# Single-block phase: four quarter-size row buffers in place of two, with the per-block aux loads moved from the sync queue to the gpsimd queue

A Trainium2 kernel in raw Bass, reviewed for correctness before it was run.

## The reference

~~~python
import numpy as np
import jax
import jax.numpy as jnp
def _softmax(x, axis=-1):
    return jax.nn.softmax(x, axis=axis)
def _gelu(x):
    return jax.nn.gelu(x, approximate=True)
def _silu(x):
    return jax.nn.silu(x)
def _sigmoid(x):
    return jax.nn.sigmoid(x)
def _layernorm(x, axis=-1, eps=1e-05):
    m = jnp.mean(x, axis=axis, keepdims=True)
    v = jnp.var(x, axis=axis, keepdims=True)
    return (x - m) / jnp.sqrt(v + eps)
def _scatter_add(tgt, idx, src, axis=0):
    return tgt.at[idx].add(src)
def _segment_sum(src, seg, n):
    return jax.ops.segment_sum(src, seg, n)
kernel_name = 'mk_seq_preln_d1_jaxref_r4_f75eec'
def setup_inputs(seed: int=0):
    np.random.seed(seed)
    _w = jnp.asarray
    def _L0_attn_setup():
        import jax, jax.numpy as jnp
        import numpy as np
        D_IN = 256
        D_OUT = 256
        key = jax.random.key(seed)
        kx, kq, kk, kv = jax.random.split(key, 4)
        x = jax.random.normal(kx, (4, 512, D_IN), dtype=jnp.float32)
        s = 1.0 / np.sqrt(D_IN)
        Wq = jax.random.uniform(kq, (D_IN, D_OUT), jnp.float32, -s, s)
        Wk = jax.random.uniform(kk, (D_IN, D_OUT), jnp.float32, -s, s)
        Wv = jax.random.uniform(kv, (D_IN, D_OUT), jnp.float32, -s, s)
        return {'x': x, 'Wq': Wq, 'Wk': Wk, 'Wv': Wv}
    _L0_attn_in = _L0_attn_setup()
    def _L0_ffn_setup():
        import jax, jax.numpy as jnp
        import numpy as np
        B, S, H = (2, 512, 256)
        E_ROUTED = 8
        TOP_K = 2
        I = 512
        key = jax.random.key(seed)
        ks = jax.random.split(key, 9)
        s = 0.02
        return {'x': jax.random.normal(ks[0], (B, S, H), dtype=jnp.float32), 'shared_gate': jax.random.normal(ks[1], (I, H), dtype=jnp.float32) * s, 'shared_up': jax.random.normal(ks[2], (I, H), dtype=jnp.float32) * s, 'shared_down': jax.random.normal(ks[3], (H, I), dtype=jnp.float32) * s, 'gate_w': jax.random.normal(ks[4], (E_ROUTED, H, I), dtype=jnp.float32) * s, 'up_w': jax.random.normal(ks[5], (E_ROUTED, H, I), dtype=jnp.float32) * s, 'down_w': jax.random.normal(ks[6], (E_ROUTED, I, H), dtype=jnp.float32) * s, 'router_w': jax.random.normal(ks[7], (E_ROUTED, H), dtype=jnp.float32) * s, 'routing_bias': jnp.zeros((E_ROUTED,), dtype=jnp.float32)}
    _L0_ffn_in = _L0_ffn_setup()
    _d = {'L0_attn_x': _L0_attn_in['x'], 'L0_attn_Wq': _L0_attn_in['Wq'], 'L0_attn_Wk': _L0_attn_in['Wk'], 'L0_attn_Wv': _L0_attn_in['Wv'], 'L0_ffn_shared_gate': _L0_ffn_in['shared_gate'], 'L0_ffn_shared_up': _L0_ffn_in['shared_up'], 'L0_ffn_shared_down': _L0_ffn_in['shared_down'], 'L0_ffn_gate_w': _L0_ffn_in['gate_w'], 'L0_ffn_up_w': _L0_ffn_in['up_w'], 'L0_ffn_down_w': _L0_ffn_in['down_w'], 'L0_ffn_router_w': _L0_ffn_in['router_w'], 'L0_ffn_routing_bias': _L0_ffn_in['routing_bias']}
    _x0 = _d['L0_attn_x']
    _d['L0_attn_x'] = jax.random.normal(jax.random.fold_in(jax.random.key(seed), 1), (8, 512, 256), dtype=_x0.dtype)
    del _x0
    return _d
def reference(L0_attn_x, L0_attn_Wq, L0_attn_Wk, L0_attn_Wv, L0_ffn_shared_gate, L0_ffn_shared_up, L0_ffn_shared_down, L0_ffn_gate_w, L0_ffn_up_w, L0_ffn_down_w, L0_ffn_router_w, L0_ffn_routing_bias):
    def _L0_attn_ref(x, Wq, Wk, Wv):
        import jax, jax.numpy as jnp
        import numpy as np
        D_IN = 256
        D_OUT = 256
        n = x.shape[1]
        q = jnp.einsum('bnd,de->bne', x, Wq)
        k = jnp.einsum('bnd,de->bne', x, Wk)
        v = jnp.einsum('bnd,de->bne', x, Wv)
        scores = jnp.einsum('bqe,bke->bqk', q, k)
        causal = jnp.tril(jnp.ones((n, n), dtype=bool))
        scores = jnp.where(causal, scores, -jnp.inf)
        attn = jax.nn.softmax(scores / jnp.sqrt(jnp.float32(k.shape[-1])), axis=-1)
        return jnp.einsum('bqk,bke->bqe', attn, v)
    def _L0_ffn_ref(x, shared_gate, shared_up, shared_down, gate_w, up_w, down_w, router_w, routing_bias):
        import jax, jax.numpy as jnp
        import numpy as np
        B, S, H = (2, 512, 256)
        E_ROUTED = 8
        TOP_K = 2
        I = 512
        b, s, h = x.shape
        shared = jnp.einsum('bsi,hi->bsh', jax.nn.silu(jnp.einsum('bsh,ih->bsi', x, shared_gate)) * jnp.einsum('bsh,ih->bsi', x, shared_up), shared_down)
        logits = jnp.einsum('bsh,eh->bse', x, router_w) + routing_bias
        probs = jax.nn.sigmoid(logits)
        scores, indices = jax.lax.top_k(probs, TOP_K)
        scores = scores / jnp.sum(scores, axis=-1, keepdims=True)
        t = b * s
        xf = x.reshape(t, h)
        idx = indices.reshape(t, TOP_K)
        sc = scores.reshape(t, TOP_K)
        w = jnp.zeros((t, E_ROUTED), dtype=x.dtype)
        w = w.at[jnp.arange(t)[:, None], idx].add(sc)
        g = jax.nn.silu(jnp.einsum('th,ehi->tei', xf, gate_w))
        u = jnp.einsum('th,ehi->tei', xf, up_w)
        combined = jnp.einsum('tei,eih,te->th', g * u, down_w, w)
        return shared + combined.reshape(b, s, h)
    x = L0_attn_x
    x = x + _L0_attn_ref(_layernorm(x, axis=-1), L0_attn_Wq, L0_attn_Wk, L0_attn_Wv)
    x = x + _L0_ffn_ref(_layernorm(x, axis=-1), L0_ffn_shared_gate, L0_ffn_shared_up, L0_ffn_shared_down, L0_ffn_gate_w, L0_ffn_up_w, L0_ffn_down_w, L0_ffn_router_w, L0_ffn_routing_bias)
    return x
_drawn_inputs = setup_inputs
def setup_inputs(seed=0):
    import zlib
    import numpy as np
    out = dict(_drawn_inputs(seed))
    spreads = {'L0_ffn_routing_bias': (0.0, 0.8)}
    factors = {'L0_ffn_gate_w': 3.398,
     'L0_ffn_up_w': 3.355,
     'L0_ffn_down_w': 3.355,
     'L0_ffn_router_w': 3.923,
     'L0_ffn_shared_gate': 2.858,
     'L0_ffn_shared_up': 2.692,
     'L0_ffn_shared_down': 2.703}
    for name, (base, spread) in spreads.items():
        noise = np.random.default_rng([zlib.crc32(name.encode()), seed]).standard_normal(out[name].shape)
        drawn = base * np.exp(spread * noise) if base else spread * noise
        out[name] = jnp.asarray(drawn.astype(out[name].dtype))
    for name, factor in factors.items():
        out[name] = (out[name] * factor).astype(out[name].dtype)
    return out
~~~

## The kernel before

This version passed the check below.

Parts that the change does not touch are left out, as marked.

~~~python
from contextlib import ExitStack
import concourse.bass as bass
from concourse import mybir
F32 = mybir.dt.float32
F16 = mybir.dt.float16
BF16 = mybir.dt.bfloat16
I32 = mybir.dt.int32
ALU = mybir.AluOpType
ACT = mybir.ActivationFunctionType
X = mybir.AxisListType.X
ds = bass.ds
P = 128
B, S, D = 8, 512, 256
T = B * S
E, TOPK, I = 8, 2, 512
NB = S // P
KD = D // P
KI = I // P
NP = NB * (NB + 1) // 2
TT = 256
BLOCKS = (TOPK * T - E) // P + E
PAIRS = (TOPK * T // P - E) // 2
SINGLES = BLOCKS - 2 * PAIRS
TAB = PAIRS + SINGLES
EPS = 1e-5
WS = 16.0
NEG = -1e30
FAR = float(1 << 20)
MAT = KD * I
WJ = 3 * MAT
CH = WJ // 4
CHUNKS = 4
REG = T + P
SPARE = E * REG
ROWS = (E + 1) * REG
RW = 2 * D + 2 * (1 + E)
RC = RW // 2
SHARED = T // TT
FFN0 = SHARED + PAIRS
assert PAIRS % 2 == 0 and SINGLES % 2 == 1
def wait(eng, sem, value):
    if isinstance(value, int) and value <= 0:
        return
    eng.wait_ge(sem, value)
def gate(eng, sem, value, passed):
    if isinstance(value, int) and value <= 0:
        return
    eng.wait_ge(sem, value)
    eng.sem_inc(passed, 1)
class Chain:
    def __init__(self, eng, sem, per, run):
        self.eng, self.sem, self.per, self.run, self.k = eng, sem, per, run, 0
    def then(self, ins):
        ins.then_inc(self.sem, 1)
        self.k += 1
        assert self.k <= self.per
        return ins
    def last(self):
        self.eng.wait_ge(self.sem, self.run * self.per + self.k)
def build(nc, x, wq_t, wk_t, wv, w_all, router, bias, out):
    with ExitStack() as ctx:
        ctx.enter_context(nc.allow_low_precision(reason="sums of whole numbers below 2^24, written as int32"))
        def sb(name, width, dt):
            return ctx.enter_context(nc.sbuf_tensor(name, [P, width], dt))
        def sem(name):
            return ctx.enter_context(nc.semaphore(name))
        rows = nc.dram_tensor("rows", [ROWS, RC], I32, kind="Internal").ap()
        w = sb("w", (E + 1) * 2 * WJ, F16)
        x1 = sb("x1", B * NB * D, F32)
        wm = sb("wm", 2 * KD * D, F16)
        wvs = sb("wvs", 2 * KD * D, F16)
        rw = sb("rw", 2 * KD * E, F16)
        biases = sb("biases", NB * E, F32)
        xn32 = sb("xn32", NB * D, F32)
        xnrow = sb("xnrow", 2 * NB * D, F16)
        tt = sb("tt", 2 * KD * S, F16)
        v = sb("v", 2 * NB * D, F16)
        xnt = sb("xnt", 2 * KD * S, F16)
        p32 = sb("p32", 2 * S, F32)
        phl = sb("phl", 4 * S, F16)
        ptr = sb("ptr", 2 * NP * P, F16)
        xrow = [sb(f"xrow{k}", NB * RW, F16) for k in range(2)]
        xn2t = sb("xn2t", 2 * KD * S, F16)
        th = sb("th", 2 * 2 * TT, F32)
        h = sb("h", 2 * KI * TT, F16)
        wst = sb("wst", 2 * CH, F32)
        ident = sb("ident", P, BF16)
        maskb = sb("maskb", P, BF16)
        tri = sb("tri", P, F16)
        ones = sb("ones", P, F16)
        halves = sb("halves", NB, F32)
        eidx = sb("eidx", E, F32)
# ... lines 93 to 114 left out
        rden = sb("rden", NB, F32)
        mask = sb("mask", NB * E, F16)
        msum = sb("msum", E, F32)
        cum = sb("cum", E, F32)
        cumh = sb("cumh", E, F16)
        pos = sb("pos", NB * E, F32)
        pm = sb("pm", TOPK * NB * E, F32)
# ... lines 122 to 126 left out
        tneg = sb("tneg", TAB, F32)
        xt = xn2t
        aux_b = xn32
        ht = v
        ysb = p32
# ... lines 132 to 135 left out
        bank = [ctx.enter_context(nc.psum_tensor(f"bank{i}", [P, 512], F32)) for i in range(8)]
        YB = (bank[4], bank[5])
        G, U, Y = [bank[0], bank[2]], [bank[1], bank[3]], bank[4]
        PT0, PT1, PT2 = bank[5], bank[6], bank[7]
        T_BANK, V_BANK, S_BANK, PV_BANK = (PT0, PT1), (PT2, U[1]), (G[1], PT0, PT1, PT2), (PT1, PT2)
        PX_BANK = PT0
# ... lines 142 to 163 left out
        xnt_in = sem("xnt_in")
        xn2t_in = sem("xn2t_in")
        xrow_in = sem("xrow_in")
        t_mm, t_hi, t_lo = sem("t_mm"), sem("t_hi"), sem("t_lo")
        v_mm, v_hi, v_lo = sem("v_mm"), sem("v_hi"), sem("v_lo")
        s_mm = sem("s_mm")
        s_max, s_nm = sem("s_max"), sem("s_nm")
        s_exp, p_hi, p_lo = sem("s_exp"), sem("p_hi"), sem("p_lo")
        pt_in = [sem(f"pt_in{q}") for q in range(NB)]
        pv_mm = sem("pv_mm")
        sum_dve = sem("sum_dve")
        x1_put = sem("x1_put")
        lg_mm, lg_read = sem("lg_mm"), sem("lg_read")
        r_exp, r_dve = sem("r_exp"), sem("r_dve")
        px_mm, px_dve = sem("px_mm"), sem("px_dve")
        sidx_rdy = sem("sidx_rdy")
        rows_in = sem("rows_in")
        cnt_mm = sem("cnt_mm")
        tab, tab2 = sem("tab"), sem("tab2")
        tio_rdy = sem("tio_rdy")
        gu_mm = sem("gu_mm")
        f_tanh, f_sg, f_h, f_hi, f_lo = sem("f_tanh"), sem("f_sg"), sem("f_h"), sem("f_hi"), sem("f_lo")
        dn_mm = sem("dn_mm")
        y_read = sem("y_read")
        xt_in = [sem("xt_in0"), sem("xt_in1")]
        ax_in = [sem("ax_in0"), sem("ax_in1")]
        aux_b_in, now_put = sem("aux_b_in"), sem("now_put")
        ht_in = [sem("ht_in0"), sem("ht_in1")]
        y_out = sem("y_out")
        out_done = sem("out_done")
        sp_past, pool_past, dve_past, act_past = (sem(f"{n}_past") for n in ("sp", "pool", "dve", "act"))
        R_STEPS = 13
        LN1_STEPS, LN2_STEPS = 7, 6
        T_STEPS, T2_STEPS = 19, 16
        ZERO_ROWS, ROWS_PER = 16, TOPK * NB * 16
        R_MASK = 7
        AW = 2 * (1 + E)
        def at(q):
            return q * (q + 1) // 2
        P32_AT, PHL_AT = (0, P, 4 * P, 0), (0, 8 * P, 2 * P, 8 * P)
        def blk(t3):
            return t3.rearrange("p (n d) -> p n d", n=NB)
        def w_ap(j, part, off, n):
            return w[:, ds(j * (2 * WJ) + (part * WJ + off), n)]
        PASSES = ((0, 0), (0, 1), (1, 0))
        block = ctx.enter_context(nc.Block())
        @block.sync
        def _(sp):
            sp.dma_start(x1[:, 0:NB * D].rearrange("p (n d) -> p n d", n=NB),
# ... lines 213 to 222 left out
            def w_load(chunk, slot):
                gate(sp, w_lo, chunk - 1, sp_past)
                sp.dma_start(wst[:, slot * CH:(slot + 1) * CH],
                             w_all[:, ds(chunk * CH, CH)]).then_inc(w_in[slot], 16)
            w_load(0, 0)
            w_load(1, 1)
# ... lines 229 to 242 left out
            def out_base(b):
                gate(sp, y_read, 2 * b + 2, sp_past)
                sp.dma_start(out[ds(b * S, S), :].rearrange("(n p) d -> p n d", p=P),
                             blk(x1[:, ds(b * (NB * D), NB * D)])).then_inc(out_done, 16)
            def xn2_transpose(b, par, last=False):
                if last:
                    sp.wait_ge(s_mm, NB * B)
                else:
                    gate(sp, gu_mm, 4 * b, sp_past)
                dst = xnt if last else xn2t
                for h2 in range(2):
                    gate(sp, xn2_lo, b * 2 + (h2 + 1), sp_past)
# ... lines 255 to 259 left out
            def batch(b, par, first=False, final=False):
# ... lines 261 to 271 left out
                if first:
                    for later in (2, 3, 4):
                        x_load(later, x_early)
                elif par and not final:
                    sp.dma_start(blk(x1[:, ds(b * (NB * D // 2) + 9 * (NB * D // 2), NB * D)]),
                                 x[ds(b * (S // 2) + 9 * (S // 2), S), :].rearrange("(n p) d -> p n d", p=P)
                                 ).then_inc(x_late, 16)
                if not first and not final:
                    xn_transpose(b + 1)
                w_load(g + 2, 0)
                w_load(g + 3, 1)
                if first:
                    sp.wait_ge(rows_in, ZERO_ROWS)
                xn2_transpose(b, par, last=final)
                if not first:
                    out_base(b - 1)
            batch(0, 0, first=True)
            with sp.Fori(1, B - 2, 2) as b:
                for s in range(2):
                    batch(b + s, (1 + s) % 2)
            batch(B - 1, (B - 1) % 2, final=True)
            def free_rows(read):
                gate(sp, gu_mm, read, sp_past)
            def free_aux(used):
                gate(sp, y_out, used, sp_past)
            def load_tile(n, slot, read, used):
                row = sp.value_load(start_tab[0:1, ds(n, 1)], min_val=0, max_val=ROWS - TT)
                free_rows(read)
                sp.dma_start_transpose(
                    xt[:, slot * 4 * TT:(slot + 1) * 4 * TT].rearrange("p (c r) -> p c r", r=TT),
                    rows[ds(row, TT), 0:D].bitcast(F16)).then_inc(xt_in[slot], 16)
                free_aux(used)
                sp.dma_start(aux[:, slot * AW:(slot + 1) * AW].rearrange("p (a c) -> p a c", a=2),
                             rows[ds(row, TT), D:RC].rearrange("(a p) c -> p a c", p=P)
                             ).then_inc(ax_in[slot], 16)
            def load_block(b, slot):
                row = sp.value_load(start_tab[0:1, ds(b + PAIRS, 1)], min_val=0, max_val=ROWS - P)
                free_rows(b + (2 * FFN0 - 1))
                sp.dma_start_transpose(
                    xt[:, slot * 4 * TT:slot * 4 * TT + 4 * P].rearrange("p (c r) -> p c r", r=P),
                    rows[ds(row, P), 0:D].bitcast(F16)).then_inc(xt_in[slot], 16)
            def load_aux(b):
                row = sp.value_load(start_tab[0:1, ds(b + PAIRS, 1)], min_val=0, max_val=ROWS - P)
                sp.dma_start(aux_b[:, ds(b * (1 + E), 1 + E)],
                             rows[ds(row, P), D:RC].bitcast(F32)).then_inc(aux_b_in, 16)
            def h_transpose(b, slot):
                if not isinstance(b, int) or b > 1:
                    gate(sp, dn_mm, b + (2 * FFN0 - 1), sp_past)
                gate(sp, f_lo, b + (2 * FFN0 + 1), sp_past)
                sp.dma_start_transpose(
                    ht[:, slot * 8 * P:(slot + 1) * 8 * P].rearrange("p (c r) -> p c r", r=P),
                    h[:, slot * 4 * TT:(slot + 1) * 4 * TT]).then_inc(ht_in[slot], 16)
            sp.wait_ge(tab, T_STEPS)
            sp.wait_ge(rows_in, ZERO_ROWS + B * ROWS_PER)
            load_tile(0, 0, 2 * SHARED - 4, 0)
            load_tile(1, 1, 2 * SHARED - 4, 0)
            out_base(B - 1)
            with sp.Fori(2, PAIRS, 2) as n:
                for s in range(2):
                    load_tile(n + s, s, n * 2 + (2 * SHARED - 2 + 2 * s), n * 32 - (32 - 32 * s))
            sp.wait_ge(tab2, T2_STEPS)
            load_block(0, 0)
            load_block(1, 1)
            with sp.Fori(0, SINGLES) as b:
                load_aux(b)
            for b in range(2):
                load_block(b + 2, b)
                h_transpose(b, b)
            with sp.Fori(2, SINGLES - 3, 2) as b:
                for s in range(2):
                    load_block(b + (2 + s), s)
                    h_transpose(b + s, s)
            load_block(SINGLES - 1, 0)
            for b in range(SINGLES - 3, SINGLES):
                h_transpose(b, b % 2)
            sp.wait_ge(y_out, 32 * PAIRS + 16 * SINGLES)
        @block.gpsimd
        def _(pool):
            cc = nc.gpsimd
            steps = [0]
            def const(ins):
                ins.then_inc(c_rdy, 1)
                steps[0] += 1
            def const_wait():
                pool.wait_ge(c_rdy, steps[0])
            const(cc.iota(tokidx[:, :], pattern=[[P, B * NB]], base=0, channel_multiplier=1))
            pool.wait_ge(c_dve, 1)
            cc.iota(xrow[0][:, 0:RW].bitcast(I32)[:, D:D + 1], pattern=[[0, 1]], base=T,
                    channel_multiplier=1).then_inc(c_pad, 1)
            const(cc.memset(ident[:, :], 0.0))
            const(cc.memset(maskb[:, :], 0.0))
            const(cc.memset(tri[:, :], 1.0))
            const(cc.memset(ones[:, :], 1.0))
            const(cc.memset(halves[:, :], -0.5))
            const_wait()
            const(cc.affine_select(out=ident[:, :], in_=ident[:, :], compare_op=ALU.not_equal, fill=1.0,
                                   base=0, pattern=[[-1, P]], channel_multiplier=1))
            const(cc.affine_select(out=maskb[:, :], in_=maskb[:, :], compare_op=ALU.is_ge, fill=NEG,
                                   base=0, pattern=[[-1, P]], channel_multiplier=1))
            const(cc.affine_select(out=tri[:, :], in_=tri[:, :], compare_op=ALU.is_gt, fill=0.0,
                                   base=0, pattern=[[1, P]], channel_multiplier=-1))
            imp = dict(allow_small_or_imprecise_dtypes=True)
            const(cc.iota(eidx[:, :], pattern=[[1, E]], base=0, channel_multiplier=0, **imp))
            const(cc.iota(base[:, :].rearrange("p (n e) -> p n e", n=NB), pattern=[[0, NB], [REG, E]],
                          base=P, channel_multiplier=0, **imp))
            const(cc.iota(tneg[:, 0:PAIRS], pattern=[[-TT, PAIRS]], base=0, channel_multiplier=0, **imp))
            const(cc.iota(tneg[:, PAIRS:TAB], pattern=[[-P, SINGLES]], base=0, channel_multiplier=0, **imp))
            const_wait()
            def rstd_of(i, lns, steps, run, rdy):
                pool.wait_ge(lns, run * steps + 6)
                cc.tensor_tensor(rstd[i][:, :], ve[i][:, :], halves[:, :], ALU.pow).then_inc(rdy, 1)
            def xn_low(b):
                pool.wait_ge(xn_hi, b + 1)
                cc.tensor_tensor(xnrow[:, :].rearrange("p (n c) -> p n c", n=NB)[:, :, D:2 * D], blk(xn32[:, :]),
                                 xnrow[:, :].rearrange("p (n c) -> p n c", n=NB)[:, :, 0:D],
                                 ALU.subtract).then_inc(xn_lo, 1)
            def w_low(g, slot, j, c):
                gate(pool, w_hi, g + 1, pool_past)
                cc.tensor_tensor(w[:, ds(j * (2 * WJ) + (WJ + c * CH), CH)], wst[:, slot * CH:(slot + 1) * CH],
                                 w[:, ds(j * (2 * WJ) + c * CH, CH)], ALU.subtract).then_inc(w_lo, 1)
            def put_idx(b, par):
                if par == 0:
                    pool.wait_ge(rows_in, ZERO_ROWS)
                cc.tensor_copy(xrow[par][:, :].bitcast(I32).rearrange("p (n c) -> p n c", n=NB)[:, :, D],
                               tokidx[:, ds(b * NB, NB)]).then_inc(idx_put, 1)
            def scatter(b, par, k):
                gate(pool, sidx_rdy, b + 1, pool_past)
                gate(pool, xrow_in, b * 16 + 16, pool_past)
                gate(pool, idx_put, b + 1, pool_past)
                for n in range(NB):
                    cc.indirect_dma_start(
                        rows, bass.IndirectOffsetOnAxis(ap=sidx[:, k * NB + n:k * NB + n + 1], axis=0),
                        xrow[par][:, n * RW:(n + 1) * RW].bitcast(I32), None).then_inc(rows_in, 16)
            rstd_of(0, ln1, LN1_STEPS, 0, rstd1_rdy)
            pool.wait_ge(xn_put, 1)
            rstd_of(0, ln1, LN1_STEPS, 1, rstd1_rdy)
            for c in range(2):
                w_low(c, c, 0, c)
            pool.wait_ge(c_dve, 1)
            pool.wait_ge(c_pad, 1)
            cc.dma_start(rows.rearrange("(e r) c -> r e c", e=E + 1)[0:P],
                         xrow[0][:, 0:RW].bitcast(I32).unsqueeze(1).to_broadcast([P, E + 1, RC])
                         ).then_inc(rows_in, 16)
            def batch(b, par, first=False, final=False):
# ... lines 416 to 418 left out
                w_low(g - 2, 0, b, 2)
                if not first and not final:
                    rstd_of(0, ln1, LN1_STEPS, b + 1, rstd1_rdy)
                w_low(g - 1, 1, b, 3)
                if not first and not final:
                    xn_low(b + 1)
                if first:
# ... lines 426 to 433 left out
            batch(0, 0, first=True)
            with pool.Fori(1, B - 2, 2) as b:
                for s in range(2):
                    batch(b + s, (1 + s) % 2)
            batch(B - 1, (B - 1) % 2, final=True)
            w_low(E * CHUNKS + 2, 0, E, 2)
            w_low(E * CHUNKS + 3, 1, E, 3)
            for q in range(NB):
                pool.wait_ge(pt_in[q], 16 * B)
            cc.iota(tio.rearrange("p (t e) -> p t e", t=PAIRS), pattern=[[1, PAIRS], [0, E]],
                    base=0, channel_multiplier=0, **imp).then_inc(tio_rdy, 1)
            put_idx(B - 1, (B - 1) % 2)
            for k in range(TOPK):
                scatter(B - 1, (B - 1) % 2, k)
            def y_add(n, slot, cnt):
                gate(pool, y_read, n + (SHARED + 1), pool_past)
                gate(pool, ax_in[slot], cnt, pool_past)
                gate(pool, y_out, n * 32, pool_past)
                for a in range(2):
                    cc.indirect_dma_start(
                        out, bass.IndirectOffsetOnAxis(
                            ap=aux[:, slot * AW + a * (1 + E):slot * AW + a * (1 + E) + 1], axis=0),
                        ysb[:, (slot * 2 + a) * D:(slot * 2 + a + 1) * D], None,
                        compute_op=ALU.add).then_inc(y_out, 16)
            def y_add_block(b, slot):
                now = aux[:, slot * AW:slot * AW + 1]
                cc.tensor_copy(now, aux_b[:, :].bitcast(I32)[:, ds(b * (1 + E), 1)]).then_inc(now_put, 1)
                gate(pool, now_put, b + 1, pool_past)
                gate(pool, y_read, b + (FFN0 + 1), pool_past)
                gate(pool, y_out, b * 16 + 32 * PAIRS, pool_past)
                cc.indirect_dma_start(
                    out, bass.IndirectOffsetOnAxis(ap=now, axis=0),
                    ysb[:, slot * 2 * D:(slot * 2 + 1) * D], None, compute_op=ALU.add).then_inc(y_out, 16)
            pool.wait_ge(out_done, 16 * B)
            pool.wait_ge(dump_in, 16)
            y_add(0, 0, 16)
            with pool.Fori(1, PAIRS - 1, 2) as n:
                for s in range(2):
                    y_add(n + s, (1 + s) % 2, n * 8 + (8 + 16 * s))
            y_add(PAIRS - 1, 1, 8 * PAIRS)
            pool.wait_ge(aux_b_in, 16 * SINGLES)
            with pool.Fori(0, SINGLES - 1, 2) as b:
                for s in range(2):
                    y_add_block(b + s, s)
            y_add_block(SINGLES - 1, 0)
        @block.scalar
        def _(act):
            a = nc.scalar
            def copy(o, i, scale=1.0):
                return a.activation(o, i, ACT.Copy, scale=scale)
            def w_split(g, slot, cnt, j, c):
                piece = wst[:, slot * CH:(slot + 1) * CH]
                act.wait_ge(w_in[slot], cnt)
                copy(piece, piece, WS).then_inc(w_scaled, 1)
                gate(act, w_scaled, g + 1, act_past)
                copy(w[:, ds(j * (2 * WJ) + c * CH, CH)], piece).then_inc(w_hi, 1)
            def xn_normalise(b):
                gate(act, ln1, b * LN1_STEPS + LN1_STEPS, act_past)
                if isinstance(b, int) and b < 2:
                    wait(act, xn_lo, b)
                else:
                    gate(act, xn2_lo, b * 2 - 2, act_past)
                for i in range(NB):
                    ins = a.activation(xn32[:, i * D:(i + 1) * D], x1[:, ds(b * (NB * D) + i * D, D)],
                                       ACT.Identity, scale=rstd[0][:, i:i + 1], bias=nmr[:, i:i + 1])
                ins.then_inc(xn_put, 1)
            def xn_high(b):
                act.wait_ge(xn_put, b + 1)
                if isinstance(b, int) and b < 2:
                    wait(act, xnt_in, 16 * b)
                else:
                    gate(act, xn2t_in, 32 * b - 32, act_past)
                    act.wait_ge(xrow_in, 16 * b - 16)
# ... lines 507 to 531 left out
            def xn2_high(b, par, h2):
                if h2 == 0:
                    act.wait_ge(xnt_in, 16 * B if isinstance(b, int) and b == B - 1 else 16 * b + 32)
                act.wait_ge(xn2_put, NB * b + 2 * h2 + 2)
                copy(xnrow[:, :].rearrange("p (n c) -> p n c", n=NB)[:, 2 * h2:2 * h2 + 2, 0:D],
                     blk(xn32[:, :])[:, 2 * h2:2 * h2 + 2]).then_inc(xn2_hi, 1)
            def batch(b, par, first=False, final=False):
# ... lines 539 to 548 left out
                if first:
                    xn_normalise(1)
                    xn_high(1)
                else:
                    w_split(b * CHUNKS + 2, 0, 32 * b + 32, b, 2)
                    w_split(b * CHUNKS + 3, 1, 32 * b + 32, b, 3)
                for q in range(NB):
# ... lines 556 to 564 left out
                    a.activation(p32[:, P32_AT[q]:P32_AT[q] + n], sbank[:, 0:n], ACT.Exp,
                                 bias=nm[:, q:q + 1], scale=1.0 / (16.0 * WS),
                                 accum_out=sums[:, q:q + 1]).then_inc(s_exp, 1)
                    if q == NB - 1 and not first:
                        act.wait_ge(lg_read, b)
                        a.activation(ez[:, :], z[:, :], ACT.Exp, scale=-1.0).then_inc(r_exp, 1)
                        tanh(2 * b - 2, 0, inline=True)
                    act.wait_ge(s_exp, NB * b + q + 1)
                    if q == 3:
                        act.wait_ge(pt_in[1], 16 * b + 16)
                    else:
                        wait(act, pt_in[3 if q == 1 else q], 16 * b)
                    copy(phl[:, PHL_AT[q]:PHL_AT[q] + n], p32[:, P32_AT[q]:P32_AT[q] + n]).then_inc(p_hi, 1)
                if not first:
                    split_h(2 * b - 2, 0, inline=True)
                    tanh(2 * b - 2, 1, inline=True)
                if not first and not final:
                    xn_normalise(b + 1)
                if not first:
                    split_h(2 * b - 2, 1, inline=True)
                    tanh(2 * b - 1, 0)
                if not first and not final:
                    xn_high(b + 1)
                if not first:
# ... lines 589 to 599 left out
            batch(0, 0, first=True)
            with act.Fori(1, B - 2, 2) as b:
                for s in range(2):
                    batch(b + s, (1 + s) % 2)
# ... lines 604 to 611 left out
            def y_copy(n, slot, cnt, free):
# ... lines 613 to 620 left out
                ins.then_inc(y_read, 1)
            def tile(n, before=None):
                ffn_half(n + SHARED, 0)
                if before is not None:
                    y_copy(n - 1, *before)
                ffn_half(n + SHARED, 1)
            def block_h(b, slot):
                act.wait_ge(gu_mm, b + (2 * FFN0 + 1))
                act.wait_ge(f_lo, b + (2 * FFN0 - 1))
                a.activation(th[:, slot * 512:(slot + 1) * 512], G[slot][:, :], ACT.Tanh,
                             scale=0.5 / WS).then_inc(f_tanh, 1)
                act.wait_ge(f_h, b + (2 * FFN0 + 1))
                if isinstance(b, int) and b < 2:
                    act.wait_ge(dn_mm, 2 * FFN0)
                else:
                    act.wait_ge(ht_in[slot], b * 8 - 8 * slot)
                copy(h[:, slot * 1024:slot * 1024 + 512], th[:, slot * 512:(slot + 1) * 512]).then_inc(f_hi, 1)
            def y_copy_block(b, slot):
# ... lines 639 to 644 left out
                a.activation(ysb[:, slot * 2 * D:(slot * 2 + 1) * D], YB[slot][:, 0:D], ACT.Copy,
                             scale=aux_b[:, ds(j + b * (1 + E), 1)]).then_inc(y_read, 1)
            act.wait_ge(tab, T_STEPS)
            tile(0)
# ... lines 649 to 654 left out
            tile(n, ((n - 1) % 2, 16 * ((n - 1) // 2 + 1), 32 * (n - 2)))
            act.wait_ge(tab2, T2_STEPS)
            y_copy(n, 1, 8 * PAIRS, 32 * (n - 1))
            block_h(0, 0)
            block_h(1, 1)
            act.wait_ge(aux_b_in, 16 * SINGLES)
            block_h(2, 0)
            y_copy_block(0, 0)
# ... lines 663 to 669 left out
        def _(dve):
# ... lines 671 to 793 left out
            def ln2_put(b, h2):
                if h2 == 0:
                    dve.wait_ge(xn_lo, b + 2 if not isinstance(b, int) or b < B - 1 else B)
                    dve.wait_ge(rstd2_rdy, b + 1)
                for i in (2 * h2, 2 * h2 + 1):
# ... lines 799 to 898 left out
            CF, INC, PREV, VAL, TMP, ONE, STEP, NBL, BASE, USED = (r_(i) for i in range(10))
            CNT = PT2[0:1, 0:E]
# ... lines 901 to 972 left out
        def _(pe):
# ... lines 974 to 984 left out
            def gate_up(t, half, j, moving, shape3, covered=False):
                if not covered:
                    pe.wait_ge(f_h, t * 2 - 2 + half + 1)
                for m, o in enumerate((G[half], U[half])):
                    for i in range(2):
                        dst = o[:, i * TT:(i + 1) * TT]
                        if shape3:
                            dst = dst.rearrange("p (n r) -> p n r", r=P)
# ... lines 993 to 999 left out
            def down(t, j, covered=False):
# ... lines 1001 to 1003 left out
                for half in range(2):
                    pe.wait_ge(f_lo, t * 2 + half + 1)
                    for i in (2 * half, 2 * half + 1):
                        for hs, ws in PASSES:
                            for a in range(2):
                                ins = mm(Y[:, a * D:(a + 1) * D],
                                         h[:, (hs * KI + i) * TT + a * P:(hs * KI + i) * TT + (a + 1) * P],
                                         w_ap(j, ws, 2 * MAT + i * D, D), start=(cnt == 0),
                                         stop=(cnt == 6 * KI - 1), skip_group_check=True)
                                cnt += 1
                    ins.then_inc(dn_mm, 1)
            def logits(r, last=False):
                pe.wait_ge(xn2t_in, r * 32 + 32)
                src, o = (xn4, PT0) if last else (xn24, Y)
                for i in range(NB):
                    cnt = 0
                    for k in range(KD):
                        for xs, ws in PASSES:
                            ins = mm(o[:, i * E:(i + 1) * E], src[:, i, xs * KD + k, :],
                                     rw[:, (ws * KD + k) * E:(ws * KD + k + 1) * E],
                                     start=(cnt == 0), stop=(cnt == 3 * KD - 1))
# ... lines 1025 to 1053 left out
            def batch(b, first=False, final=False):
# ... lines 1055 to 1065 left out
                for m in range(2):
                    if m == 0:
                        wait(pe, x1_put, NB * b)
                    for i in range(2):
                        cnt = 0
                        for k in range(KD):
                            for xs, ws in PASSES:
                                ins = mm(V_BANK[m][:, i * D:(i + 1) * D], xn4[:, 2 * m + i, xs * KD + k, :],
                                         wvs[:, (ws * KD + k) * D:(ws * KD + k + 1) * D],
                                         start=(cnt == 0), stop=(cnt == 3 * KD - 1))
# ... lines 1076 to 1104 left out
                    prefix(b - 1)
                pe.wait_ge(v_lo, 2 * b + 2)
                pe.wait_ge(s_exp, NB * b + 4)
                pv(b)
                if not first:
                    down(ta, 0, covered=True)
                    down(tb, 0)
            batch(0, first=True)
            with pe.Fori(1, B - 1) as b:
                batch(b)
            batch(B - 1, final=True)
            pe.wait_ge(x1_put, NB * B)
            logits(B - 1, last=True)
            ta, tb = SHARED - 2, SHARED - 1
            gate_up(ta, 0, 0, half_batch(xn4, 0), True)
            prefix(B - 1)
            gate_up(ta, 1, 0, half_batch(xn4, 0), True)
            pe.wait_ge(px_dve, 3 * B)
            mm(PT2[:, 0:E], ones[:, :], cumh[:, :], start=True, stop=True).then_inc(cnt_mm, 1)
            gate_up(tb, 0, 0, half_batch(xn4, 1), True)
            down(ta, 0)
            gate_up(tb, 1, 0, half_batch(xn4, 1), True)
            def expert(entry):
                return pe.value_load(w_tab[0:1, ds(entry, 1)], min_val=0, max_val=E)
            def block_gate_up(b, slot):
                j = expert(b + PAIRS)
                pe.wait_ge(xt_in[slot], b * 8 + (8 * PAIRS + 16 - 8 * slot))
                pe.wait_ge(f_h, b + (2 * FFN0 - 1))
                for m, o in enumerate((G[slot], U[slot])):
                    cnt = 0
                    for k in range(KD):
                        for xs, ws in PASSES:
                            c = slot * 8 + xs * KD + k
                            ins = mm(o[:, :], xt[:, c * P:(c + 1) * P], w_ap(j, ws, m * MAT + k * I, I),
                                     start=(cnt == 0), stop=(cnt == 3 * KD - 1))
                            cnt += 1
                ins.then_inc(gu_mm, 1)
            def block_down(b, slot):
                j = expert(b + PAIRS)
                pe.wait_ge(ht_in[slot], b * 8 + (16 - 8 * slot))
                pe.wait_ge(y_read, FFN0 if isinstance(b, int) and b == 0 else b + (FFN0 - 1))
                cnt = 0
                for i in range(KI):
                    for hs, ws in PASSES:
                        c = slot * 8 + hs * KI + i
                        ins = mm(YB[slot][:, 0:D], ht[:, c * P:(c + 1) * P], w_ap(j, ws, 2 * MAT + i * D, D),
                                 start=(cnt == 0), stop=(cnt == 3 * KI - 1))
                        cnt += 1
                ins.then_inc(dn_mm, 1)
            def tile(n, slot, cnt, j, j_before):
                t = n + SHARED
                moving = lambda c: xt[:, (slot * 4 + c) * TT:(slot * 4 + c + 1) * TT]
                pe.wait_ge(xt_in[slot], cnt)
                gate_up(t, 0, j, moving, False)
                down(t - 1, expert(n - 1) if j_before is None else j_before)
                gate_up(t, 1, j, moving, False)
            pe.wait_ge(tab, T_STEPS)
            pe.wait_ge(w_lo, (E + 1) * CHUNKS)
            tile(0, 0, 16, expert(0), 0)
            with pe.Fori(1, PAIRS - 1, 2) as n:
                j = expert(n)
                tile(n, 1, n * 8 + 8, j, None)
                j_next = expert(n + 1)
                tile(n + 1, 0, n * 8 + 24, j_next, j)
            tile(PAIRS - 1, 1, 8 * PAIRS, expert(PAIRS - 1), None)
            pe.wait_ge(tab2, T2_STEPS)
            block_gate_up(0, 0)
            down(FFN0 - 1, expert(PAIRS - 1))
            block_gate_up(1, 1)
            block_gate_up(2, 0)
            block_down(0, 0)
            with pe.Fori(3, SINGLES, 2) as b:
                for s in range(2):
                    block_gate_up(b + s, 1 - s)
                    block_down(b + (s - 2), 1 - s)
            for b in range(SINGLES - 2, SINGLES):
                block_down(b, b % 2)
def kernel(**inputs):
    import numpy as np
    import concourse.bacc as bacc
    from concourse.bass_utils import run_bass_kernel_spmd
    g = lambda n: np.asarray(inputs[n])
    nc = bacc.Bacc("TRN2", target_bir_lowering=False, num_devices=1)
    def up(a):
        return a.reshape(KD, P, I).transpose(1, 0, 2).reshape(P, KD * I)
    def down(a):
        return a.reshape(KI, P, D).transpose(1, 0, 2).reshape(P, KI * D)
    cols = [up(g("L0_ffn_shared_gate").T), up(g("L0_ffn_shared_up").T), down(g("L0_ffn_shared_down").T)]
    for e in range(E):
        cols += [up(g("L0_ffn_gate_w")[e]), up(g("L0_ffn_up_w")[e]), down(g("L0_ffn_down_w")[e])]
    arrays = {
        "x": np.ascontiguousarray(g("L0_attn_x").reshape(T, D)),
        "wq_t": np.ascontiguousarray(g("L0_attn_Wq").T),
        "wk_t": np.ascontiguousarray(g("L0_attn_Wk").T),
        "wv": np.ascontiguousarray(g("L0_attn_Wv")),
        "w_all": np.ascontiguousarray(np.concatenate(cols, axis=1)),
        "router": np.ascontiguousarray(g("L0_ffn_router_w").T),
        "bias": np.ascontiguousarray(g("L0_ffn_routing_bias")),
    }
    aps = {n: nc.dram_tensor(n, a.shape, F32, kind="ExternalInput").ap() for n, a in arrays.items()}
    out = nc.dram_tensor("out", (T + P, D), F32, kind="ExternalOutput").ap()
# ... lines 1206 to 1209 left out
~~~

## The change

The tail of the kernel handles 15 single 128-row expert blocks. The change divides the transposed-row buffer `xt` into four quarters, so the sync engine can fetch rows up to four blocks ahead instead of two. Each quarter gets its own arrival semaphore, and the first two blocks may be fetched as soon as the second-to-last pair tile has been consumed. The small index and weight loads for the blocks move to gpsimd, between the pair tiles' scatter-adds, so they no longer sit on the sync queue ahead of the block transposes.

~~~diff
--- before.py
+++ after.py
@@ -36,9 +36,9 @@
 RW = 2 * D + 2 * (1 + E)
 RC = RW // 2
 SHARED = T // TT
 FFN0 = SHARED + PAIRS
-assert PAIRS % 2 == 0 and SINGLES % 2 == 1
+assert PAIRS % 2 == 0 and SINGLES % 4 == 3 and PAIRS // 2 - 1 <= SINGLES
 def wait(eng, sem, value):
     if isinstance(value, int) and value <= 0:
         return
     eng.wait_ge(sem, value)
@@ -184,9 +184,9 @@
         gu_mm = sem("gu_mm")
         f_tanh, f_sg, f_h, f_hi, f_lo = sem("f_tanh"), sem("f_sg"), sem("f_h"), sem("f_hi"), sem("f_lo")
         dn_mm = sem("dn_mm")
         y_read = sem("y_read")
-        xt_in = [sem("xt_in0"), sem("xt_in1")]
+        xt_in = [sem(f"xt_in{i}") for i in range(4)]
         ax_in = [sem("ax_in0"), sem("ax_in1")]
         aux_b_in, now_put = sem("aux_b_in"), sem("now_put")
         ht_in = [sem("ht_in0"), sem("ht_in1")]
         y_out = sem("y_out")
@@ -303,18 +303,17 @@
                 free_aux(used)
                 sp.dma_start(aux[:, slot * AW:(slot + 1) * AW].rearrange("p (a c) -> p a c", a=2),
                              rows[ds(row, TT), D:RC].rearrange("(a p) c -> p a c", p=P)
                              ).then_inc(ax_in[slot], 16)
-            def load_block(b, slot):
+            def load_block(b, q):
                 row = sp.value_load(start_tab[0:1, ds(b + PAIRS, 1)], min_val=0, max_val=ROWS - P)
-                free_rows(b + (2 * FFN0 - 1))
+                if isinstance(b, int) and b < 4:
+                    free_rows(2 * FFN0 - 2 + 2 * (q // 2))
+                else:
+                    free_rows(b + (2 * FFN0 - 3))
                 sp.dma_start_transpose(
-                    xt[:, slot * 4 * TT:slot * 4 * TT + 4 * P].rearrange("p (c r) -> p c r", r=P),
-                    rows[ds(row, P), 0:D].bitcast(F16)).then_inc(xt_in[slot], 16)
-            def load_aux(b):
-                row = sp.value_load(start_tab[0:1, ds(b + PAIRS, 1)], min_val=0, max_val=ROWS - P)
-                sp.dma_start(aux_b[:, ds(b * (1 + E), 1 + E)],
-                             rows[ds(row, P), D:RC].bitcast(F32)).then_inc(aux_b_in, 16)
+                    xt[:, q * 4 * P:(q + 1) * 4 * P].rearrange("p (c r) -> p c r", r=P),
+                    rows[ds(row, P), 0:D].bitcast(F16)).then_inc(xt_in[q], 16)
             def h_transpose(b, slot):
                 if not isinstance(b, int) or b > 1:
                     gate(sp, dn_mm, b + (2 * FFN0 - 1), sp_past)
                 gate(sp, f_lo, b + (2 * FFN0 + 1), sp_past)
@@ -329,21 +328,18 @@
             with sp.Fori(2, PAIRS, 2) as n:
                 for s in range(2):
                     load_tile(n + s, s, n * 2 + (2 * SHARED - 2 + 2 * s), n * 32 - (32 - 32 * s))
             sp.wait_ge(tab2, T2_STEPS)
-            load_block(0, 0)
-            load_block(1, 1)
-            with sp.Fori(0, SINGLES) as b:
-                load_aux(b)
-            for b in range(2):
-                load_block(b + 2, b)
-                h_transpose(b, b)
-            with sp.Fori(2, SINGLES - 3, 2) as b:
-                for s in range(2):
-                    load_block(b + (2 + s), s)
-                    h_transpose(b + s, s)
-            load_block(SINGLES - 1, 0)
-            for b in range(SINGLES - 3, SINGLES):
+            for b in range(4):
+                load_block(b, b)
+            for b in range(3):
+                h_transpose(b, b % 2)
+                load_block(b + 4, b)
+            with sp.Fori(0, SINGLES // 4 - 1) as i:
+                for s in range(3, 7):
+                    h_transpose(i * 4 + s, s % 2)
+                    load_block(i * 4 + (s + 4), s % 4)
+            for b in range(SINGLES - 4, SINGLES):
                 h_transpose(b, b % 2)
             sp.wait_ge(y_out, 32 * PAIRS + 16 * SINGLES)
         @block.gpsimd
         def _(pool):
@@ -454,8 +450,12 @@
                         out, bass.IndirectOffsetOnAxis(
                             ap=aux[:, slot * AW + a * (1 + E):slot * AW + a * (1 + E) + 1], axis=0),
                         ysb[:, (slot * 2 + a) * D:(slot * 2 + a + 1) * D], None,
                         compute_op=ALU.add).then_inc(y_out, 16)
+            def load_aux(b):
+                row = pool.value_load(start_tab[0:1, ds(b + PAIRS, 1)], min_val=0, max_val=ROWS - P)
+                cc.dma_start(aux_b[:, ds(b * (1 + E), 1 + E)],
+                             rows[ds(row, P), D:RC].bitcast(F32)).then_inc(aux_b_in, 16)
             def y_add_block(b, slot):
                 now = aux[:, slot * AW:slot * AW + 1]
                 cc.tensor_copy(now, aux_b[:, :].bitcast(I32)[:, ds(b * (1 + E), 1)]).then_inc(now_put, 1)
                 gate(pool, now_put, b + 1, pool_past)
@@ -466,11 +466,15 @@
                     ysb[:, slot * 2 * D:(slot * 2 + 1) * D], None, compute_op=ALU.add).then_inc(y_out, 16)
             pool.wait_ge(out_done, 16 * B)
             pool.wait_ge(dump_in, 16)
             y_add(0, 0, 16)
-            with pool.Fori(1, PAIRS - 1, 2) as n:
-                for s in range(2):
-                    y_add(n + s, (1 + s) % 2, n * 8 + (8 + 16 * s))
+            pool.wait_ge(tab2, T2_STEPS)
+            with pool.Fori(1, PAIRS // 2) as i:
+                y_add(i * 2 - 1, 1, i * 16)
+                load_aux(i - 1)
+                y_add(i * 2, 0, i * 16 + 16)
+            for b in range(PAIRS // 2 - 1, SINGLES):
+                load_aux(b)
             y_add(PAIRS - 1, 1, 8 * PAIRS)
             pool.wait_ge(aux_b_in, 16 * SINGLES)
             with pool.Fori(0, SINGLES - 1, 2) as b:
                 for s in range(2):
@@ -1125,17 +1129,19 @@
             down(ta, 0)
             gate_up(tb, 1, 0, half_batch(xn4, 1), True)
             def expert(entry):
                 return pe.value_load(w_tab[0:1, ds(entry, 1)], min_val=0, max_val=E)
-            def block_gate_up(b, slot):
+            def block_gate_up(b, q, before):
+                slot = q % 2
+                cnt = before * 16 + (16 if q > 1 else 16 + 8 * PAIRS)
                 j = expert(b + PAIRS)
-                pe.wait_ge(xt_in[slot], b * 8 + (8 * PAIRS + 16 - 8 * slot))
+                pe.wait_ge(xt_in[q], cnt)
                 pe.wait_ge(f_h, b + (2 * FFN0 - 1))
                 for m, o in enumerate((G[slot], U[slot])):
                     cnt = 0
                     for k in range(KD):
                         for xs, ws in PASSES:
-                            c = slot * 8 + xs * KD + k
+                            c = q * 4 + xs * KD + k
                             ins = mm(o[:, :], xt[:, c * P:(c + 1) * P], w_ap(j, ws, m * MAT + k * I, I),
                                      start=(cnt == 0), stop=(cnt == 3 * KD - 1))
                             cnt += 1
                 ins.then_inc(gu_mm, 1)
@@ -1167,17 +1173,18 @@
                 j_next = expert(n + 1)
                 tile(n + 1, 0, n * 8 + 24, j_next, j)
             tile(PAIRS - 1, 1, 8 * PAIRS, expert(PAIRS - 1), None)
             pe.wait_ge(tab2, T2_STEPS)
-            block_gate_up(0, 0)
+            block_gate_up(0, 0, 0)
             down(FFN0 - 1, expert(PAIRS - 1))
-            block_gate_up(1, 1)
-            block_gate_up(2, 0)
+            block_gate_up(1, 1, 0)
+            block_gate_up(2, 2, 0)
             block_down(0, 0)
-            with pe.Fori(3, SINGLES, 2) as b:
-                for s in range(2):
-                    block_gate_up(b + s, 1 - s)
-                    block_down(b + (s - 2), 1 - s)
+            with pe.Fori(0, SINGLES // 4) as i:
+                for s in range(4):
+                    b = i * 4 + (3 + s)
+                    block_gate_up(b, (3 + s) % 4, i if s == 0 else i + 1)
+                    block_down(b - 2, (1 + s) % 2)
             for b in range(SINGLES - 2, SINGLES):
                 block_down(b, b % 2)
 def kernel(**inputs):
     import numpy as np
~~~

## The check

The check is the build for the chip, then a run in the instruction-level simulator with its race detector on. The run must end, and the outputs must be finite and agree with the reference within bounds. The ways it can end:

A. it passes
B. a data race: two accesses to the same memory (SBUF, PSUM or DRAM) that nothing orders, a PSUM bank conflict among them
C. a semaphore race: a wait that different increments can meet, or an increment or clear that is not ordered with a wait and can change what the wait sees
D. deadlock or hang: instructions wait on each other for ever, whether the build finds the cycle, the simulator stops, or the run times out
E. NaN or inf turns up in an output or on the way
F. wrong values: finite, but they differ from the reference by more than the check allows
G. a read of memory that was never written or still holds another tile's data, or an access out of bounds
H. the build refuses the kernel: no space, an operand or instruction that the hardware rules do not allow, or a check of the builder such as low-precision accumulation
I. the chip stops the program with an error

## The review, before the run

Constants: PAIRS = 28, SINGLES = 15, SHARED = 16, FFN0 = 44. The new assert holds: 15 % 4 = 3 and 13 <= 15.

**xt data (SP writes, PE reads).** A tile slot spans 1024 columns and a quarter 512, so quarters 0 and 1 lie in slot 0 and quarters 2 and 3 in slot 1.
- Blocks 0 and 1 wait `gu_mm` >= 86. That is both halves of tile 26 (t = 42), the last user of slot 0.
- Blocks 2 and 3 wait 88, the end of tile 27 in slot 1.
- Later blocks wait `b + (2 * FFN0 - 3)` = b + 85, exactly when block b-4 has been read.
- No bytes are overwritten early.

**xt_in counts.** Semaphores 0 and 1 carry 14 tiles each, 224 in all, before any block. `before * 16 + 16 + 8 * PAIRS` is right for q = 0 and 1, and `before * 16 + 16` for q = 2 and 3. In the PE loop, b = 3 gets before = 0, b = 4..6 get 1 and b = 7 gets 1. All are correct.

**xt_in ownership: the least trusted place.** Quarter 1 takes its space from tile slot 0 but its semaphore from tile slot 1.
- Tile 27 is loaded with `load_tile(n + s, s, ...)` at n = 26, s = 1, and increments `xt_in[1]` from 208 to 224. PE waits for it with `tile(PAIRS - 1, 1, 8 * PAIRS, ...)`, that is, `xt_in[1]` >= 224.
- Block 1 also increments `xt_in[1]`, now gated only by `free_rows(2 * FFN0 - 2 + 2 * (q // 2))` = 86.
- That count comes from `gate_up` of tile 26, which PE finishes before it waits for tile 27. Tile 26 waits on `xt_in[0]` alone.
- SP's other waits in between (`y_out` >= 832 for tile 27's aux slot, `tab2`) do not depend on tile 27's row transpose landing either.

So tile 27's transpose and block 1's transpose can both be in flight on `xt_in[1]`. From 208, 16 increments from any mixture of the two meet the wait for 224. PE could then multiply slot 1 before all of tile 27 has arrived.

Sharing the SP queue does not help. The Trainium skill page "DMA: Bandwidth & Descriptors" says completion is not FIFO per issuing engine, and asks for one semaphore per in-flight slot. The old `load_block(1, 1)` waited `b + (2 * FFN0 - 1)` = 88, after PE's wait, so it had no such overlap. In practice tile 27's load probably lands first and the values come out right, but a happens-before detector should object. Block 0 is safe: `gu_mm` = 86 follows PE's wait for `xt_in[0]` >= 224. Semaphores 2 and 3 are new and carry no tile.

**SP loop.** Loads run 0..3, 4..6, then 7..14 in two trips with q = s % 4. The transposes of h run 0..2, 3..10, 11..14. All 15 of each appear once with correct parity. The gate of `load_block(b + 4)` needs only block b's gate-up, and `h_transpose(b)` ahead of it needs nothing of a later block, so no cycle forms.

**PE loop.** Gate-up covers 3..14 and down covers 1..12, with 13 and 14 afterwards. Bank parity is q % 2 = b % 2, and the `f_h` and `y_read` waits are unchanged.

**aux loads on gpsimd.** Trips i = 1..13 load 0..12, then 13 and 14, giving 15 × 16 = 240 on `aux_b_in`. Both waits ask for the full total. `rows` is complete because `y_add(0, 0, 16)` waits `ax_in[0]`, whose DMA SP issues after the full `rows_in` wait. `start_tab` is covered by the `tab2` wait. `aux_b` aliases `xn32`, whose last batch was consumed earlier.

**y_add counts.** Tile 2i-1 waits 16i and tile 2i waits 16i + 16, the same values as before.

**Remaining doubts.** The gpsimd wait on `tab2` after `y_add(0)` would deadlock if DVE built that table only after all pair tiles, and that code is not shown. The register-addressed plain DMA on gpsimd is new here, though dtype and shape match. Numerics are unchanged.

Chances: A 17%, B 5%, C 66%, D 5%, E 1%, F 2%, G 1%, H 2%, I 1%.

Forecast: C

## The result

The version failed with a semaphore race.

~~~text
SemaphoreRace: SP (I-553) increments semaphore 172:xt_in1 from 224 to 240 and is not ordered after PE (I-5501)'s wait for it >= 224, which can be met by SP (I-507) (incremented it to 224) and also by this update: on hardware the wait may pass after either.
~~~

## The repair

A later version passed the same check. Against the failing version:

~~~diff
--- before.py
+++ after.py
@@ -179,19 +179,20 @@
         sidx_rdy = sem("sidx_rdy")
         rows_in = sem("rows_in")
         cnt_mm = sem("cnt_mm")
         tab, tab2 = sem("tab"), sem("tab2")
         tio_rdy = sem("tio_rdy")
         gu_mm = sem("gu_mm")
         f_tanh, f_sg, f_h, f_hi, f_lo = sem("f_tanh"), sem("f_sg"), sem("f_h"), sem("f_hi"), sem("f_lo")
         dn_mm = sem("dn_mm")
         y_read = sem("y_read")
-        xt_in = [sem(f"xt_in{i}") for i in range(4)]
+        xt_in = [sem("xt_in0"), sem("xt_in1")]
+        xb_in = [sem(f"xb_in{i}") for i in range(4)]
         ax_in = [sem("ax_in0"), sem("ax_in1")]
         aux_b_in, now_put = sem("aux_b_in"), sem("now_put")
         ht_in = [sem("ht_in0"), sem("ht_in1")]
         y_out = sem("y_out")
         out_done = sem("out_done")
         sp_past, pool_past, dve_past, act_past = (sem(f"{n}_past") for n in ("sp", "pool", "dve", "act"))
         R_STEPS = 13
         LN1_STEPS, LN2_STEPS = 7, 6
         T_STEPS, T2_STEPS = 19, 16
@@ -306,19 +307,19 @@
                              ).then_inc(ax_in[slot], 16)
             def load_block(b, q):
                 row = sp.value_load(start_tab[0:1, ds(b + PAIRS, 1)], min_val=0, max_val=ROWS - P)
                 if isinstance(b, int) and b < 4:
                     free_rows(2 * FFN0 - 2 + 2 * (q // 2))
                 else:
                     free_rows(b + (2 * FFN0 - 3))
                 sp.dma_start_transpose(
                     xt[:, q * 4 * P:(q + 1) * 4 * P].rearrange("p (c r) -> p c r", r=P),
-                    rows[ds(row, P), 0:D].bitcast(F16)).then_inc(xt_in[q], 16)
+                    rows[ds(row, P), 0:D].bitcast(F16)).then_inc(xb_in[q], 16)
             def h_transpose(b, slot):
                 if not isinstance(b, int) or b > 1:
                     gate(sp, dn_mm, b + (2 * FFN0 - 1), sp_past)
                 gate(sp, f_lo, b + (2 * FFN0 + 1), sp_past)
                 sp.dma_start_transpose(
                     ht[:, slot * 8 * P:(slot + 1) * 8 * P].rearrange("p (c r) -> p c r", r=P),
                     h[:, slot * 4 * TT:(slot + 1) * 4 * TT]).then_inc(ht_in[slot], 16)
             sp.wait_ge(tab, T_STEPS)
             sp.wait_ge(rows_in, ZERO_ROWS + B * ROWS_PER)
@@ -1126,21 +1127,20 @@
             pe.wait_ge(px_dve, 3 * B)
             mm(PT2[:, 0:E], ones[:, :], cumh[:, :], start=True, stop=True).then_inc(cnt_mm, 1)
             gate_up(tb, 0, 0, half_batch(xn4, 1), True)
             down(ta, 0)
             gate_up(tb, 1, 0, half_batch(xn4, 1), True)
             def expert(entry):
                 return pe.value_load(w_tab[0:1, ds(entry, 1)], min_val=0, max_val=E)
             def block_gate_up(b, q, before):
                 slot = q % 2
-                cnt = before * 16 + (16 if q > 1 else 16 + 8 * PAIRS)
                 j = expert(b + PAIRS)
-                pe.wait_ge(xt_in[q], cnt)
+                pe.wait_ge(xb_in[q], before * 16 + 16)
                 pe.wait_ge(f_h, b + (2 * FFN0 - 1))
                 for m, o in enumerate((G[slot], U[slot])):
                     cnt = 0
                     for k in range(KD):
                         for xs, ws in PASSES:
                             c = q * 4 + xs * KD + k
                             ins = mm(o[:, :], xt[:, c * P:(c + 1) * P], w_ap(j, ws, m * MAT + k * I, I),
                                      start=(cnt == 0), stop=(cnt == 3 * KD - 1))
                             cnt += 1
~~~

## Which parts matter

Each of these was run through the same check:

- only the part of the repair at lines 188 to 188 (from `xt_in = [sem(f"xt_in{i}") for i in range(4)]`) of the failing version: was refused by the build ("IndexError: list index out of range /   line 1214, in kernel: build(nc, **aps, out=out) /   line 211, in build: @block.sync")
- the repair without its part at lines 315 to 315 (from `rows[ds(row, P), 0:D].bitcast(F16)).then_inc(xt_in[q], 16)`) of the failing version: was refused by the build ("IndexError: list index out of range /   line 1213, in kernel: build(nc, **aps, out=out) /   line 211, in build: @block.sync")
- the repair without its part at lines 1135 to 1137 (from `cnt = before * 16 + (16 if q > 1 else 16 + 8 * PAIRS)`) of the failing version: was refused by the build ("IndexError: list index out of range /   line 1214, in kernel: build(nc, **aps, out=out) /   line 977, in build: @block.tensor")

## Why

**The fault.** `xt_in[1]` serves two streams that are now partly in flight together. The odd pair tiles use it through `load_tile(n + s, s, ...)`. Block 1 uses it through `.then_inc(xt_in[q], 16)` with q = 1.

**The counts.** PAIRS is 28, so there are 14 odd tiles and each adds 16. The thirteen up to tile 25 bring `xt_in[1]` to 208, and tile 27 brings it to 224. PE waits for that value in `tile(PAIRS - 1, 1, 8 * PAIRS, ...)`. It is PE's only wait for 224 on this semaphore, because the odd tiles in the loop wait `n * 8 + 8`, which is at most 208. Block 1's load then takes the semaphore from 224 to 240. These are the three parties in the message.

**The missing order.** Block 1 waits `free_rows(2 * FFN0 - 2 + 2 * (q // 2))`. With FFN0 = 44 and q // 2 = 0 this is `gu_mm` >= 86. Each tile raises `gu_mm` by two, so 86 is reached by the second half of tile 26 (t = 42).

In PE's program that `gate_up` comes before the wait for `xt_in[1]` >= 224. SP can therefore issue block 1 while PE has yet to pass that wait. If block 1's increments came while the count stood at 208, they alone, or mixed with tile 27's, would meet 224.

The threshold is right for the bytes. Quarter 1 lies in tile slot 0, whose last reader is tile 26. The semaphore, however, belongs to tile slot 1, whose last waiter is tile 27. Block 0 escapes because its tile partner on `xt_in[0]` is tile 26, whose wait comes before `gu_mm` reaches 86.

In the earlier version `load_block(1, 1)` waited `b + (2 * FFN0 - 1)` = 88. PE reaches 88 only after passing the wait for 224, so the sharing was harmless there.

**The repair.** It leaves `xt_in` with two semaphores for the tiles and adds four, `xb_in`, for the blocks. `load_block` increments `xb_in[q]`, and `block_gate_up` waits `xb_in[q]` >= `before * 16 + 16`. Only tile loads can now meet the wait for 224, and the early gate at 86 stays. This removes the second incrementer rather than hiding it, so it is a cure.

The three parts belong together: the declaration, the increment and the wait. Each partial run was refused with `IndexError: list index out of range`, because some use still indexed `xt_in` beyond its two entries. Those refusals show that the parts depend on each other in the build. They say nothing about the race itself.

The four-quarter layout, the reshaped SP and PE loops, and the aux loads on gpsimd are unchanged by the repair and passed with it, so none of them is a fault by itself.

**What is not settled.** Raising block 1's gate to 88 while keeping the shared semaphore should also order the two, at the price of the early fetch; this was not run. No run shows whether PE ever actually read slot 1 too early.

## On a chip

It could do harm on a chip: PE could pass the wait for 224 with part of tile 27's rows not yet in `xt` and multiply stale data, giving wrong values with no error. The Trainium skill page "DMA: Bandwidth & Descriptors" reports such early passes on trn2 when two DMAs in flight share one semaphore, and says completion is not FIFO per issuing engine. SP issues tile 27's load before block 1's, with its waits for `y_out` >= 832, `tab2` and `gu_mm` >= 86 between them, so the harm may be rare; no run above measures it.

## The review in hindsight

The review was right in the letter, the semaphore and the pair of loads. The deciding step was to check the ownership of the semaphore apart from the ownership of the bytes: "Quarter 1 takes its space from tile slot 0 but its semaphore from tile slot 1." It then placed `gu_mm` = 86 before PE's wait for 224, and compared that with the old gate of 88.

One support was given without its reason. It stated that SP's `tab2` wait does not "depend on tile 27's row transpose landing", although the code that raises `tab2` is left out. The shown lines do supply a reason: gpsimd waits for `tab2` before tile 1's `y_add`, and SP issues tile 27's transpose after tile 26's wait for `y_out` >= 800, which needs the `y_add` of tiles 0 to 24. If `tab2` needed that transpose, the kernel would deadlock.

## What to carry to other kernels

When a load is allowed to start earlier, check its new gate twice: against the last reader of the bytes it overwrites, and against the last wait on the semaphore it increments. After a buffer is divided anew, those two may belong to different old slots. If an increment can be issued before an earlier wait on the same semaphore has passed, and that wait can also be met by it, give the new stream its own semaphore, as the repair did, or gate it behind that wait; two DMAs on one queue are not ordered in completion.
